# A change to a kernel

A Trainium2 kernel in raw Bass. Each change is traced through the code before it is run; then its result is given, and at the end why.

## The inputs

From the reference program:

~~~python
kernel_name = 'mk_prb_d1_jaxref_r8_b8db9f'
~~~

The reference program's inputs, by name, type and shape:

~~~text
L0_attn_x: float32 [4, 512, 256]
L0_attn_Wq: float32 [256, 256]
L0_attn_Wk: float32 [256, 16]
L0_attn_Wv: float32 [256, 16]
L0_attn_Wo: float32 [256, 256]
L0_attn_bo: float32 [256]
L0_ffn_router_w: float32 [256, 64]
L0_ffn_router_bias: float32 [64]
L0_ffn_wg: float32 [64, 256, 64]
L0_ffn_wu: float32 [64, 256, 64]
L0_ffn_wd: float32 [64, 64, 256]
L0_ffn_swg: float32 [2, 256, 256]
L0_ffn_swu: float32 [2, 256, 256]
L0_ffn_swd: float32 [2, 256, 256]
~~~

## The kernel

This version passes the check below. Parts that the changes do not touch are left out, as marked.

~~~python
import itertools
from contextlib import ExitStack
import numpy as np
import concourse.bass as bass
from concourse import mybir
B, L, D = 4, 512, 256
H, HD = 16, 16
ROT = HD // 4
WINDOW = 64
ROPE_BASE = 10000.0
MASKED = -1.0e9
E, F, TOPK = 64, 64, 4
S, HS = 2, 256
P = 128
NT = B * L // P
TPB = L // P
NC = D // P
QB = P // WINDOW
NBLK = NT * TOPK + E - 1
NQK = (H + 1) * HD
NPROJ = NQK + HD + E
FC = S * HS // P
QPARTS = (0, 0, 0, 1, 1, 2)
KPARTS = (0, 1, 2, 0, 1, 0)
SROWS = len(QPARTS) * HD
MROWS = 2
GT = 2
WE = 2 * NC * F
EPS = 1e-5
def layout_constants():
    pos = np.arange(L, dtype=np.float32)
    inv = np.exp(-np.log(np.float32(ROPE_BASE)) * (np.arange(0, 2 * ROT, 2).astype(np.float32) / np.float32(2 * ROT))).astype(np.float32)
    theta = (pos[:, None] * inv[None, :]).astype(np.float32)
    part = np.arange(P)
    rows = lambda a: np.ascontiguousarray(a.reshape(TPB, P, ROT).transpose(1, 0, 2).reshape(P, TPB * ROT))
    f32 = {
# ... lines 37 to 43 stand in the diff
    }
    q, j = part % WINDOW, np.arange(P)
    band = (j[None, :] > q[:, None]) & (j[None, :] <= q[:, None] + WINDOW)
    first = band & (j[None, :] >= WINDOW)
    top = (part < WINDOW)[:, None]
    cost = lambda ok: np.where(ok, 0.0, MASKED)
    b16 = {
# ... lines 51 to 55 left out
        "spread": np.tile(np.where(top, np.eye(P)[:, :WINDOW], 0.0), (1, H // 2)),
        "before": (part[:, None] < part[None, :]),
        "ones": np.ones((P, P)),
        "ramp": np.tile(np.arange(P), (P, 1)),
    }
    pack = lambda d: ({n: a.shape[1] for n, a in d.items()}, np.concatenate([np.asarray(a, np.float32) for a in d.values()], 1))
    w32, a32 = pack(f32)
# ... lines 63 to 76 stand in the diff
    for n, w in widths.items():
        r[n] = t[:, o:o + w]
        o += w
    return r
# ... lines 81 to 83 left out
    def take(self, n, dt=mybir.dt.float32):
        wide = dt in (mybir.dt.float32, mybir.dt.int32, mybir.dt.uint32)
        words = n if wide else n // 2
        v = self.t[:, self.o:self.o + words]
        self.o += words
        assert self.o <= self.t.shape[1], (self.o, self.t.shape)
        return v if dt == mybir.dt.float32 else v.bitcast(dt)
def build(nc, x, Wq, Wk, Wv, Wo, bo, router_w, router_bias, wg, wu, wd, swg, swu, swd, c32, c16, w32, w16, out):
# ... lines 92 to 98 left out
    psum = ctx.enter_context(nc.psum_tensor("bank", [P, 8 * 512], f32))
    bank = [psum[:, i * 512:(i + 1) * 512] for i in range(8)]
    cf, cb = sb("cf", [P, c32.shape[1]]), sb("cb", [P, c16.shape[1]], bf16)
    xnT = sb("xnT", [P, NC, NT * P])
    wall = sb("wall", [P, E * WE])
    wdn = sb("wdn", [P, E // 2 * D])
    xall = sb("xall", [P, NT * TOPK * D])
    spare = sb("spare", [P, 4864])
    bias_sb = sb("bias_sb", [P, E])
# ... lines 108 to 110 left out
    wslice = sb("wslice", [1, 3, P], i32)
# ... lines 112 to 116 left out
    k32, k16 = columns(cf, w32), columns(cb, w16)
    ident, identb = k32["ident"], k16["identb"]
    sm = Region(small)
    stats = sm.take(TPB * 6).rearrange("p (t s) -> p t s", s=6)
    mv = sm.take(NT * 2).rearrange("p (t s) -> p t s", s=2)
# ... lines 122 to 128 stand in the diff
    brow = sm.take(2 * P)
    diag, onesf = brow[:, 0:P], brow[:, P:2 * P]
    EG = 8
    GW = EG * WE
    x_b = x.rearrange("b (t p) d -> b p t d", p=P)
    xio = Region(wall[:, 6 * GW:])
    x_in = [xio.take(TPB * D).rearrange("p (t d) -> p t d", d=D) for _ in range(B)]
    early = Region(spare)
    x_n = [early.take(TPB * D).rearrange("p (t d) -> p t d", d=D) for _ in range(B)]
    ar = Region(xall)
    qk = ar.take(NT * NQK).rearrange("p (t h d) -> p t h d", h=H + 1, d=HD)
# ... lines 140 to 142 left out
    wproj = ar.take(NC * NPROJ).rearrange("p (c n) -> p c n", c=NC)
# ... lines 144 to 149 left out
    v0 = ar.take(NT * 32).rearrange("p (t d) -> p t d", d=32)
# ... lines 151 to 156 left out
    negmaxT = [ar.take(P, bf16) for _ in range(2)]
    rden = ar.take(H)
    rt = Region(wdn)
    logit = rt.take(NT * E).rearrange("p (t e) -> p t e", e=E)
# ... lines 161 to 167 stand in the diff
    rg = Region(spare)
    wcur = [rg.take(WE) for _ in range(NW)]
    used_up = Region(small)
    xrow = [rg.take(D) for _ in range(NX // 2)] + [used_up.take(D) for _ in range(NX // 2)]
# ... lines 172 to 179 left out
    GN = GT * P
    af = Region(xall)
    wsh = af.take(NC * 2 * S * HS).rearrange("p (c g n f) -> p c g n f", c=NC, g=2, n=S)
    wshd = af.take(FC * D).rearrange("p (k d) -> p k d", k=FC)
    wo_sb = af.take(NC * D).rearrange("p (c d) -> p c d", c=NC)
    bo_sb = af.take(D)
    aT = af.take(NT * NC * P).rearrange("p (t c n) -> p t c n", t=NT, c=NC)
# ... lines 187 to 189 left out
    th, ah = [af.take(GN) for _ in range(2)], [af.take(GN) for _ in range(2)]
    yk = wall[:, 0:NT * TOPK * D].rearrange("p (t k d) -> p t k d", t=NT, k=TOPK)
    out_t = out.rearrange("b (t p) d -> (b t) p d", p=P)
    small_bank = bank[6]
# ... lines 194 to 200 stand in the diff
        for g in range(NT // GT + 1):
            for k in range(FC):
                if g < NT // GT:
                    yield "hidden", g * FC + k
# ... lines 205 to 213 stand in the diff
        done = sum(on_dve(j) == on_dve(i) for j in range(i + 1))
# ... lines 215 to 221 stand in the diff
                pe.wait_ge(sem, n)
        def transpose_x(T):
# ... lines 224 to 244 stand in the diff
            if i == 0:
                pe.wait_ge(s["q_part"], 3 * T + 3)
                pe.wait_ge(s["k_split"], T // TPB + 1)
            if T or i:
                pe.wait_ge(s["q_out"], 2 * T + i)
            o = bank[4][:, :].bitcast(bf16).rearrange("p (h n) -> p h n", n=P)
            for h in range(8):
                ins = pe.transpose(o[0:SROWS, h, :], qtok[T % 2][:, 8 * i + h, :, :].rearrange("p c d -> p (c d)"), identb)
            ins.then_inc(s["q_T"], 1)
            if i == 0:
                small_free()
                pe.transpose(small16[0:SROWS + MROWS, 0:P], ktok[:, T, :], identb).then_inc(s["k_T"], 1)
                small_reader.append((s["k_out"], T + 1))
        def maxima(T, w):
# ... lines 259 to 267 left out
            for e in range(2):
                pe.matmul(bank[e][:, :].rearrange("p (g n) -> p g n", g=4), identb, m, start=True, stop=False,
                          skip_group_check=True)
                for g in range(4):
                    h = 2 * (4 * e + g)
                    ins = pe.matmul(bank[e][:, g * P:(g + 1) * P],
                                    qS[0:SROWS, T % 2, w, h:h + 2, :].rearrange("p g q -> p (g q)"),
                                    kS[0:SROWS, b % 2, at:at + P], start=False, stop=True, skip_group_check=True)
                ins.then_inc(s["by_query"], 1)
        def place(T):
            pe.wait_ge(s["mpart"], 2 * T + 2)
            small_free()
            pe.transpose(small16[0:MROWS * H, 0:P], negmax[T % 2].rearrange("p m n -> p (m n)"),
                         identb).then_inc(s["max_T"], 1)
            small_reader.append((s["max_out"], T + 1))
        def scores(T, w):
            b, t = divmod(T, TPB)
            at = t * P + w * WINDOW
# ... lines 286 to 291 stand in the diff
                    pe.wait_ge(s["exp"], n - 1)
                pe.matmul(bank[2 + e][:, :], m, k16["spread"], start=True, stop=False)
                pe.matmul(bank[2 + e][:, :].rearrange("p (g q) -> p g q", g=8), kS[0:SROWS + MROWS, b % 2, at:at + P],
                          qS[0:SROWS + MROWS, T % 2, w, 8 * e:8 * e + 8, :], start=False,
                          stop=True).then_inc(s["by_key"], 1)
        def weigh(T, w):
            n = QB * T + w
            pe.wait_ge(s["exp"], 2 * n + 2)
# ... lines 300 to 307 left out
            for j in range(4):
                ins = pe.matmul(bank[5][32 * j:32 * j + 32, w * 256:(w + 1) * 256], v,
                                probs[n % 2][:, j * 256:(j + 1) * 256], start=True, stop=True)
            ins.then_inc(s["weighted"], 1)
        def tokens(T):
            pe.wait_ge(s["o_out"], T + 1)
            small_free()
            for g in range(4):
                ins = pe.transpose(small_bank[:, g * P:(g + 1) * P], oT[:, g, :], ident)
            ins.then_inc(s["o_T"], 1)
            small_reader.append((s["a_tok"], T + 1))
        def attention(T):
            pe.wait_ge(s["a_tok"], T + 1)
            for c in range(NC):
# ... lines 322 to 350 stand in the diff
            reader = [None] * len(banks)
            for n, (kind, i) in enumerate(shared_units()):
                o = banks[n % len(banks)]
                if reader[n % len(banks)]:
                    sem, at = reader[n % len(banks)]
                    pe.wait_ge(sem, at)
                if kind == "hidden":
                    g, k = divmod(i, FC)
                    ex, f0 = divmod(k * P, HS)
                    if i == 0:
                        pe.wait_ge(s["wsh"], LOADS["wsh"])
                    for half in range(2):
                        for c in range(NC):
                            ins = pe.matmul(o[:, half * GN:(half + 1) * GN], wsh[:, c, half, ex, f0:f0 + P],
# ... lines 365 to 367 left out
                else:
# ... lines 369 to 377 left out
                    for k in range(FC):
                        ins = pe.matmul(o[:, 0:D], hs[T // GT % 2][:, k, t * P:(t + 1) * P], wshd[:, k, :], start=False,
# ... lines 380 to 382 left out
        def turn(b):
# ... lines 384 to 389 left out
            for c in range(NC):
                ins = pe.transpose(o[:, c * P:(c + 1) * P], xrow[b % NX][:, c::NC], ident)
# ... lines 392 to 398 left out
        def up(i):
# ... lines 400 to 406 left out
            for c in range(NC):
                ins = pe.matmul(bank[1 + i % NB][:, 0:P], wcur[i % NW][:, c * 2 * F:(c + 1) * 2 * F],
# ... lines 409 to 414 left out
        def down(i):
            if i == 0:
                pe.wait_ge(s["aT"], NT)
                pe.wait_ge(s["o_out"], NT)
                pe.wait_ge(s["wdn"], LOADS["wdn"])
            pe.wait_ge(s["h"], i + 1)
            if i >= 2:
                sem, n = y_copied(i - 2)
                pe.wait_ge(sem, n)
            o = pe.snap(down_reg[i // 4 % 2][i % 4], min_val=0, max_val=(E // 2 - 1) * D)
            pe.matmul(y_bank(i), hT[i % NB], wdn[:, bass.ds(o, D)], start=True, stop=True).then_inc(s["down"], 1)
# ... lines 426 to 438 stand in the diff
            if T > 1:
# ... lines 440 to 457 stand in the diff
                stack(T + 1, 1)
# ... lines 459 to 465 stand in the diff
        find_block(0)
        for i in range(NBLK + 4):
            if FIRST <= i < XB:
                turn(i)
# ... lines 470 to 473 left out
            if 1 <= i <= NBLK:
                up(i - 1)
            find_block(i + 1)
        pe.wait_ge(s["q_out"], 2 * NT)
# ... lines 478 to 492 stand in the diff
            act.activation(xnT[:, :, T * P:(T + 1) * P], bank[T % 2][:, 0:D].rearrange("p (c n) -> p c n", c=NC),
# ... lines 494 to 501 stand in the diff
                act.wait_ge(s["q_T"], 2 * (T - 2) + 2)
            for part in range(3):
                yield
                n, first = QPARTS.count(part), QPARTS.index(part)
                if part == 0:
                    act.wait_ge(s["roped"], T + 1)
                else:
                    act.wait_ge(s["q_left"], 2 * T + part)
                source = q if part == 0 else rest[part - 1]
                act.activation(qt[:, :, first:first + n, :], source.unsqueeze(2).to_broadcast([P, H, n, HD]),
                               ACT.Copy).then_inc(s["q_part"], 1)
                if part < 2:
                    yield
# ... lines 515 to 545 left out
        def shared():
# ... lines 547 to 553 left out
        def turn(b):
# ... lines 555 to 563 left out
            act.activation(xall[:, b * D:(b + 1) * D], bank[7 * (b % 2)][:, 0:D], ACT.Copy).then_inc(s["gT_out"], 1)
        def silu(i):
            act.wait_ge(s["up"], i + 1)
            if i >= NB:
                act.wait_ge(s["h"], i - NB + 1)
            act.activation(sg[i % NB][0:F], bank[1 + i % NB][0:F, 0:P], ACT.Silu).then_inc(s["silu"], 1)
        def copy_y(i):
            if on_dve(i):
                return
            act.wait_ge(s["down"], i + 1)
            if i >= NY:
                act.wait_ge(s[f"y{i % NY}"], i // NY * 16)
            act.activation(yb[i % NY], y_bank(i), ACT.Copy).then_inc(s["y_out"], 1)
# ... lines 577 to 596 stand in the diff
        stack(0, 1)
        route = routing()
        for T in range(NT + 2):
            last = 0 < T <= NT
            turning = rotate(T + 2) if T + 2 < NT else iter(())
            next(turning, None)
            next(turning, None)
            if last:
# ... lines 605 to 612 left out
                stack(T + 1, 0)
            next(turning, None)
            next(turning, None)
            if T + 1 < NT:
# ... lines 617 to 622 stand in the diff
            for _ in range(sum(route_at(T))):
                next(route, None)
        for _ in route:
            pass
# ... lines 627 to 633 left out
        shared()
    def vector(dve):
        rs_n = [0]
        def rs(ins):
# ... lines 638 to 668 stand in the diff
            if t == 0 and b >= 2:
                dve.wait_ge(s["by_key"], XT((b - 1) * TPB - 1))
            dve.tensor_copy(kS[0:SROWS + MROWS, b % 2, WINDOW + t * P:WINDOW + (t + 1) * P],
                            small16[0:SROWS + MROWS, 0:P]).then_inc(s["k_out"], 1)
        def maxima(T, w):
            for e in range(2):
                dve.wait_ge(s["by_query"], PER_T * T + 2 * w + e + 1)
# ... lines 676 to 691 left out
        def tokens(T):
            o = small_bank[:, :].rearrange("p (j c) -> p j c", c=2 * HD)
            dve.wait_ge(s["o_T"], T + 1)
            if T:
                dve.wait_ge(s["a_T"], T)
            dve.reciprocal(rden.unsqueeze(2), o[:, :, HD:HD + 1]).then_inc(s["rden"], 1)
            dve.wait_ge(s["rden"], T + 1)
            dve.tensor_tensor(a_tok.rearrange("p (j c) -> p j c", c=HD), o[:, :, 0:HD],
                              rden.unsqueeze(2).to_broadcast([P, H, HD]), ALU.mult).then_inc(s["a_tok"], 1)
        route_n = [0]
        def chain(ins):
            route_n[0] += 1
            ins.then_inc(s["route"], 1)
            dve.wait_ge(s["route"], route_n[0])
        over_tiles = lambda v: v.unsqueeze(1).to_broadcast([P, NT, E])
        over_k = lambda v: v.unsqueeze(2).to_broadcast([P, NT, TOPK])
        def routing():
# ... lines 709 to 716 stand in the diff
                if t % 8 == 7:
                    chain(ins)
                    yield
            for t in range(NT):
                ins = dve.max_index(arg8[:, t, :], top8[:, t, :], biased[:, t, :])
                if t % 8 == 7:
                    chain(ins)
# ... lines 724 to 746 stand in the diff
            dve.wait_ge(s["totals_read"], 1)
            chain(dve.memset(cmp, 1.0))
            chain(dve.tensor_tensor_scan(ends, cmp, total, 0.0, ALU.mult, ALU.add))
# ... lines 750 to 756 stand in the diff
                yield
            dve.wait_ge(s["rank_read"], 2)
            for k in range(TOPK):
                chain(dve.tensor_tensor(product, onehot[:, k], biased, ALU.mult))
# ... lines 761 to 763 left out
            dve.tensor_copy(slot_i[:, :, :], pos_f[:, :, :]).then_inc(s["slots"], 1)
            chain(dve.scalar_tensor_tensor(y_row[:, :, :].rearrange("p t k -> p k t"), pick, float(P),
                                           pos_f[:, :, :].rearrange("p t k -> p k t"), ALU.mult, ALU.add))
            chain(dve.scalar_tensor_tensor(ends, ends, 1.0, k32["ends"], ALU.max, ALU.add))
            chain(dve.tensor_scalar(cmp, ends, k32["row"], None, ALU.is_le))
            chain(dve.tensor_reduce(blk_expert, cmp, AX.X, ALU.add))
            chain(dve.tensor_scalar(blk_expert, blk_expert, float(E - 1), None, ALU.min))
# ... lines 771 to 777 stand in the diff
            chain(dve.tensor_scalar(diag, expert_row, float(E // 2), None, ALU.is_ge))
            chain(dve.tensor_scalar(halfmask[:, :], diag, k32["half"], None, ALU.is_equal))
            chain(dve.scalar_tensor_tensor(onesf, diag, -float(E // 2), expert_row, ALU.mult, ALU.add))
            chain(dve.tensor_scalar(wslice[0:1, 1, :], onesf[0:1, :], float(D), None, ALU.mult))
            chain(dve.scalar_tensor_tensor(diag[0:1, :], expert_row[0:1, :], -1.0, k16["ramp"][0:1, :], ALU.mult, ALU.add))
# ... lines 783 to 788 stand in the diff
            yield
            yield
            dve.wait_ge(s["expo"], 1)
            chain(dve.tensor_reduce(esum, expo, AX.X, ALU.add))
# ... lines 793 to 803 left out
        def hidden(i):
# ... lines 805 to 808 left out
            for half in (slice(0, F), slice(F, P)):
                ins = dve.scalar_tensor_tensor(hT[i % NB][half], u, halfmask[half, i:i + 1], sg[i % NB][0:F],
# ... lines 811 to 819 left out
        def shared():
            banks = [bank[i] for i in (0, 4, 7, 1, 2)]
            for n, (kind, i) in enumerate(shared_units()):
# ... lines 823 to 834 left out
                else:
# ... lines 836 to 838 left out
                    dve.tensor_tensor(acc[:, T, :], acc[:, T, :], o[:, 0:D], ALU.add).then_inc(s["based"], 1)
# ... lines 840 to 842 left out
        def sum_up(T):
            a = acc[:, T, :]
            dve.wait_ge(s["based"], T + 1)
            if T < NT - 1:
                dve.wait_ge(s[f"fetched{T}"], TOPK * 16)
            for k in range(TOPK):
                if T == NT - 1:
                    dve.wait_ge(s[f"last_fetched{k}"], 16)
                if k:
# ... lines 852 to 868 stand in the diff
            steps = route_at(T)
            if T < NT:
                maxima(T, 0)
            if T > 1:
# ... lines 873 to 884 left out
                place(T)
            for _ in range(steps[2]):
                next(route, None)
            for _ in range(steps[3]):
# ... lines 889 to 894 stand in the diff
            if i >= 4:
                copy_y(i - 4)
            if i >= 1:
                hidden(i - 1)
        hidden(NBLK - 1)
        shared()
    def gpsimd(pool):
        pool.memset(v0[:, :, :], 1.0).then_inc(s["v_fill"], 1)
        pool.memset(v1[:, :, :], 1.0).then_inc(s["v_fill"], 1)
        pool.wait_ge(s["v_fill"], 2)
        pool.memset(v1[0:WINDOW, :, 0:HD], 0.0).then_inc(s["v_fill"], 1)
        pool.memset(ktok[:, :, :], 1.0).then_inc(s["fill"], 1)
        for i in range(2):
            pool.memset(kS[:, i, 0:WINDOW], 0.0).then_inc(s["fill"], 1)
        pool.wait_ge(s["fill"], last_fill)
        prep_n = [0]
        def prep(ins):
            prep_n[0] += 1
            ins.then_inc(s["prep"], 1)
# ... lines 914 to 921 stand in the diff
            cs = k32["cos"].rearrange("p (t d) -> p t d", d=ROT)
            sn = k32["sin"].rearrange("p (t d) -> p t d", d=ROT)
            pool.tensor_tensor(krope[0], x1, cs, ALU.mult)
            pool.tensor_tensor(krope[1], x2, sn, ALU.mult)
            pool.tensor_tensor(krope[2], x1, sn, ALU.mult)
            prep(pool.tensor_tensor(krope[3], x2, cs, ALU.mult))
            pool.tensor_tensor(x1, krope[0], krope[1], ALU.subtract)
            prep(pool.tensor_tensor(x2, krope[2], krope[3], ALU.add))
            prep(pool.tensor_scalar(k, k, HD ** -0.5, None, ALU.mult))
            parts = ktok[:, ts, 0:SROWS].rearrange("p t (i d) -> p t i d", d=HD)
            twice = lambda v: v.unsqueeze(2).to_broadcast([P, TPB, 2, HD])
            pool.tensor_copy(parts[:, :, 0:4:3, :], twice(k))
            prep(pool.tensor_copy(parts[:, :, 5, :], k))
            prep(pool.tensor_tensor(krest[0], k, parts[:, :, 5, :], ALU.subtract))
            prep(pool.tensor_copy(parts[:, :, 1:5:3, :], twice(krest[0])))
            prep(pool.tensor_tensor(krest[1], krest[0], parts[:, :, 1, :], ALU.subtract))
            pool.tensor_copy(parts[:, :, 2, :], krest[1]).then_inc(s["k_split"], 1)
        def rotate(T):
            t = T % TPB
            pool.wait_ge(s["proj_qk"], T + 1)
            q, qt = qk[:, T, 0:H, :], qtok[T % 2]
            x12 = q[:, :, 0:2 * ROT].rearrange("p h (i d) -> p h i d", i=2)
            over = lambda v: v[:, t * ROT:(t + 1) * ROT].unsqueeze(1).unsqueeze(1).to_broadcast([P, H, 2, ROT])
            pool.tensor_tensor(rope[0], x12, over(k32["cos"]), ALU.mult)
            prep(pool.tensor_tensor(rope[1], x12, over(k32["sin"]), ALU.mult))
            pool.tensor_tensor(x12[:, :, 0], rope[0][:, :, 0], rope[1][:, :, 1], ALU.subtract)
            pool.tensor_tensor(x12[:, :, 1], rope[0][:, :, 1], rope[1][:, :, 0], ALU.add).then_inc(s["roped"], 1)
            yield
            pool.wait_ge(s["roped"], T + 1)
            for part in range(2):
                pool.wait_ge(s["q_part"], 3 * T + part + 1)
                if part:
                    pool.wait_ge(s["q_left"], 2 * T + 1)
                pool.tensor_tensor(rest[part], q if part == 0 else rest[0], qt[:, :, QPARTS.index(part), :],
                                   ALU.subtract).then_inc(s["q_left"], 1)
# ... lines 957 to 963 stand in the diff
                    pool.indirect_dma_start(out=xs_d, out_offset=bass.IndirectOffsetOnAxis(ap=slot_i[:, T, k:k + 1], axis=0),
                                            in_=x_n[b][:, t, :], in_offset=None).then_inc(s["scattered"], 16)
                    yield
        expert_reg = [ctx.enter_context(pool.register(f"expert{i}")) for i in range(4)]
        def pick_weights(i):
            if i == 0:
                pool.wait_ge(s["wslice"], 1)
                pool.wait_ge(s["scattered"], NT * TOPK * 16)
            if i < E and i % EG == 0:
                pool.wait_ge(s[f"w{i // EG}"], LOADS["w"])
            if i >= NW:
                pool.wait_ge(s["up"], i - NW + 1)
            if i % 4 == 0:
# ... lines 977 to 992 stand in the diff
            for i in range(3):
                next(turning, None)
                next(slots, None)
                if i < 2:
                    next(slots, None)
        for _ in slots:
# ... lines 999 to 1001 left out
        pool.wait_ge(s["weights"], NBLK)
# ... lines 1003 to 1006 left out
        for T in range(NT):
# ... lines 1008 to 1015 left out
                    pool.tensor_tensor(acc[:, T, cols], acc[:, T, cols], bo_sb[:, cols], ALU.add).then_inc(s["begun"], 1)
    def sync(sp):
        for b in range(B):
            sp.dma_start(x_in[b], x_b[b]).then_inc(s[f"x{b}"], 16)
        def load_experts(groups):
            for i in groups:
                es = slice(i * EG, (i + 1) * EG)
                for g, w in enumerate((wg, wu)):
                    src = w[es].rearrange("e (p c) f -> p c e f", c=NC)
                    for c in range(NC):
                        n = (2 * c + g) * F
                        sp.dma_start(wall_v[:, es, n:n + F], src[:, c]).then_inc(s[f"w{i}"], 16)
                        yield
        sp.wait_ge(s["wproj"], LOADS["wproj"])
        sp.wait_ge(s["c16"], 16)
# ... lines 1031 to 1037 stand in the diff
            sp.dma_start(v1[0:WINDOW, b * TPB + 1:(b + 1) * TPB, 0:HD],
                         v0[WINDOW:P, b * TPB:(b + 1) * TPB - 1, 0:HD]).then_inc(s[f"v1_{b}"], 16)
        def load_down():
            for j in range(0, E // 2, EG):
                for h in range(2):
                    e = h * E // 2 + j
                    sp.dma_start(wdn_v[h * F:(h + 1) * F, j:j + EG], wd[e:e + EG].rearrange("j f d -> f j d")).then_inc(s["wdn"], 16)
                    yield
        def place(T):
            sp.wait_ge(s["max_out"], T + 1)
            if T >= 2:
                sp.wait_ge(s["by_key"], XT(T - 2))
            for i in range(MROWS):
                dst = qS[SROWS + i:SROWS + i + 1, T % 2, :, :, :].rearrange("o w (g i) q -> o (w g) (i q)", i=2)
                sp.dma_start(dst, negmaxT[T % 2][i * H:(i + 1) * H, :]).then_inc(s[f"placed{T % 2}"], 16)
        def store_aT(T):
            sp.wait_ge(s["aT"], T + 1)
            sp.dma_start(aT_d[T], aTb[T % 2].rearrange("p c n -> p (c n)")).then_inc(s[f"aT_stored{T % 2}"], 16)
        def load_block(b):
            if b == 0:
                sp.wait_ge(s["scattered"], NT * TOPK * 16)
                sp.wait_ge(s["gate"], 1)
# ... lines 1060 to 1066 stand in the diff
            if T == DOWN_AT:
                sp.wait_ge(s["gate"], 1)
# ... lines 1069 to 1074 stand in the diff
                for b in range(NX):
                    load_block(b)
            if T > 1:
                store_aT(T - 2)
        def store_y(i):
            sem, n = y_copied(i)
            sp.wait_ge(sem, n)
            sp.dma_start(y_d[i * P:(i + 1) * P, :], yb[i % NY]).then_inc(s[f"y{i % NY}"], 16)
        def load_late():
            sp.wait_ge(s["up"], LATE_AT)
# ... lines 1085 to 1107 left out
        for _ in late:
# ... lines 1109 to 1111 left out
        for b in range(B):
            ts = slice(b * TPB, (b + 1) * TPB)
# ... lines 1114 to 1116 left out
        for T in range(NT):
# ... lines 1118 to 1131 left out
    (w32, c32), (w16, c16) = layout_constants()
# ... lines 1133 to 1140 left out
~~~

## The check

Each version is built for the chip and then run in the instruction-level simulator with its race detector on. The run must end, and the outputs must be finite and agree with the reference within bounds. A version can fail by a data race, a semaphore race, a deadlock, NaN or inf, wrong values, a read of memory that it has not written, or a refusal by the build. The simulator fills memory that was never written with NaN and refuses most reads of bytes that still belong to an earlier tile.

## Change 1, to the kernel above

~~~diff
--- before.py
+++ after.py
@@ -37,7 +37,6 @@
         "ident": np.eye(P),
         "cos": rows(np.cos(theta)),
         "sin": rows(np.sin(theta)),
-        "experts": np.tile(np.arange(E), (P, 1)),
         "ends": np.tile(P * np.arange(E), (P, 1)),
         "row": P * part[:, None],
         "half": (part // F)[:, None],
@@ -63,14 +62,14 @@
     w16, a16 = pack(b16)
     return (w32, a32), (w16, (a16.view(np.uint32) >> 16).astype(np.uint16))
 SEMAPHORES = (
-    "x0 x1 x2 x3 c32 wproj c16 bias scattered wsh wshd wo v1_0 v1_1 v1_2 v1_3 placed0 placed1 bo aT_stored0 aT_stored1 "
+    "x0 x1 x2 x3 c32 router wproj c16 bias scattered wsh wshd wo v1_0 v1_1 v1_2 v1_3 placed0 placed1 bo aT_stored0 aT_stored1 "
     "w0 w1 w2 w3 w4 w5 w6 w7 wdn aT_back0 aT_back1 aT_back2 aT_back3 acc0 acc1 acc2 acc3 xrow0 xrow1 xrow2 xrow3 xrow4 xrow5 xrow6 xrow7 y0 y1 y2 y3 y4 y5 out "
-    "x_T proj q_T k_T by_query max_T by_key weighted o_T a_T shared projected g_T up down "
+    "x_T logits proj q_T k_T by_query max_T by_key weighted o_T a_T shared projected g_T up down "
     "totals ranked expert_row "
-    "root xT_out proj_qk expo q_part q_out exp o_out aT th gT_out silu y_out "
-    "stats moments var rs normed logit proj_v route earlier totals_read rank_read slots "
+    "root xT_out logit proj_qk expo q_part q_out exp o_out aT th gT_out silu y_out "
+    "stats moments var scaled rs normed proj_v biased route member totals_read rank_read slots "
     "diag wslice shifted gate k_out max mpart max_out rden a_tok ah hs h y_out_dve based sum "
-    "v_fill fill prep roped k_split q_left weights begun "
+    "v_fill fill normed_pool prep roped k_split q_left weights begun "
 ).split() + [f"fetched{T}" for T in range(NT - 1)] + [f"last_fetched{k}" for k in range(TOPK)]
 def columns(t, widths):
     r, o = {}, 0
@@ -122,7 +121,7 @@
     var, rstd, newt = sm.take(NT), sm.take(NT), sm.take(NT)
     top8 = sm.take(NT * 8).rearrange("p (t k) -> p t k", k=8)
     arg8 = sm.take(NT * 8, u32).rearrange("p (t k) -> p t k", k=8)
-    pick = sm.take(TOPK * NT).rearrange("p (k t) -> p k t", k=TOPK)
+    pick = sm.take(TOPK * NT, bf16).rearrange("p (k t) -> p k t", k=TOPK)
     total, ends, starts, cmp = sm.take(E), sm.take(E), sm.take(E), sm.take(E)
     blk_expert, unread = sm.take(1), sm.take(1)
     esum, emax = sm.take(NT), sm.take(NT)
@@ -161,7 +160,6 @@
     biased = rt.take(NT * E).rearrange("p (t e) -> p t e", e=E)
     onehot = rt.take(TOPK * NT * E, bf16).rearrange("p (k t e) -> p k t e", k=TOPK, e=E)
     member = rt.take(NT * E, bf16).rearrange("p (t e) -> p t e", e=E)
-    earlier = rt.take((NT + 1) * E, bf16).rearrange("p (t e) -> p t e", e=E)
     product = rt.take(NT * E).rearrange("p (t e) -> p t e", e=E)
     expo = biased
     NX, NB, NY, NW = 8, 3, 6, 4
@@ -194,7 +192,7 @@
     small16 = small_bank[:, :].bitcast(bf16)
     rows = lambda w: w.rearrange("(p c) n -> p c n", c=NC)
     PER_T = QB * 2
-    LOADS = {"wproj": 4 * 16, "wsh": 2 * S * 16, "wo": 4 * 16, "w": 2 * NC * 16, "wdn": E // EG * 16}
+    LOADS = {"wproj": 3 * 16, "wsh": 2 * S * 16, "wo": 4 * 16, "w": 2 * NC * 16, "wdn": E // EG * 16}
     XT = lambda T: (T + 1) * PER_T
     last_fill = 1 + 2
     def shared_units():
@@ -205,9 +203,15 @@
                 if g and k % 2:
                     yield "project", (g - 1) * GT + k // 2
     FIRST = 4
-    ROUTE = ((2, 2, 2, 2, 1), (2, 2, 2, 1, 3), (2, 2, 2, 1, 1), (1, 0, 0, 0, 1))
+    ROUTE = ((2, 2, 2, 2, 2), (2, 2, 2, 1, 2), (2, 2, 2, 1, 1), (1, 0, 0, 0, 1))
     route_at = lambda T: ROUTE[T] if T < len(ROUTE) else (1, 0, 1, 0, 0)
-    SLOTS_AT = 27
+    MEMBERS_AT, SLOTS_AT = 10, 22
+    NORM = ((0,), (1,), (2, 3))
+    def normed(T):
+        b, t = divmod(T, TPB)
+        return (s["normed"], 2 * b + t + 1) if t < 2 else (s["normed_pool"], 2 * b + t - 1)
+    PROJECT = 6
+    proj_bank = lambda T: bank[(4, 5, 6, 7, 5)[T] if T < 5 else 7]
     on_dve = lambda i: i < XB and i % 3 == 2
     N_Y_ACT = sum(not on_dve(i) for i in range(NBLK))
     def y_copied(i):
@@ -215,7 +219,10 @@
         return (s["y_out_dve"] if on_dve(i) else s["y_out"]), done
     y_bank = lambda i: bank[5 + i % 2][:, 0:D]
     def tensor(pe):
-        small_reader = []
+        small_reader, wide_reader = [], []
+        def wide_free():
+            for sem, n in wide_reader[-1]:
+                pe.wait_ge(sem, n)
         def small_free():
             if small_reader:
                 sem, n = small_reader[-1]
@@ -224,21 +231,36 @@
             b, t = divmod(T, TPB)
             if T == 0:
                 pe.wait_ge(s["c32"], 16)
-            pe.wait_ge(s["normed"], T + 1)
+            pe.wait_ge(*normed(T))
             if T >= 2:
                 pe.wait_ge(s["xT_out"], T - 1)
             pe.transpose(bank[T % 2][:, 0:P], x_n[b][:, t, 0::NC], ident)
             pe.transpose(bank[T % 2][:, P:2 * P], x_n[b][:, t, 1::NC], ident).then_inc(s["x_T"], 1)
+        def logits(T):
+            if T == 0:
+                pe.wait_ge(s["router"], 16)
+            pe.wait_ge(s["xT_out"], T + 1)
+            for c in range(NC):
+                ins = pe.matmul(bank[2 + T // 8][:, T % 8 * E:(T % 8 + 1) * E], xnT[:, c, T * P:(T + 1) * P],
+                                wproj[:, c, NQK + HD:], start=c == 0, stop=c == NC - 1)
+            ins.then_inc(s["logits"], 1)
         def project(T):
             if T == 0:
                 pe.wait_ge(s["wproj"], LOADS["wproj"])
-            pe.wait_ge(s["xT_out"], T + 1)
-            if T >= 4:
-                pe.wait_ge(s["proj_v"], T - 3)
-            o = bank[2 + T % 4][:, 0:NPROJ]
-            ts = slice(T * P, (T + 1) * P)
-            pe.matmul(o, xnT[:, 0, ts], wproj[:, 0, :], start=True, stop=False)
-            pe.matmul(o, xnT[:, 1, ts], wproj[:, 1, :], start=False, stop=True).then_inc(s["proj"], 1)
+            if T == 4:
+                pe.wait_ge(s["proj_qk"], 2)
+                pe.wait_ge(s["proj_v"], 2)
+            if T == 5:
+                pe.wait_ge(s["proj_qk"], 4)
+                pe.wait_ge(s["proj_v"], 4)
+            if T > 5:
+                wide_free()
+            for c in range(NC):
+                ins = pe.matmul(proj_bank(T)[:, 0:NQK + HD], xnT[:, c, T * P:(T + 1) * P], wproj[:, c, 0:NQK + HD],
+                                start=c == 0, stop=c == NC - 1)
+            ins.then_inc(s["proj"], 1)
+            if T >= 5:
+                wide_reader.append(((s["proj_qk"], T + 1), (s["proj_v"], T + 1)))
         def stack(T, i):
             if T == 0 and i == 0:
                 pe.wait_ge(s["c16"], 16)
@@ -286,6 +308,9 @@
             if w == 0:
                 pe.wait_ge(s[f"placed{T % 2}"], (T // 2 + 1) * MROWS * 16)
             m = k16["maskT_first" if t == 0 and w == 0 else "maskT"]
+            if T == 0 and w == 0:
+                pe.wait_ge(s["biased"], 2)
+                pe.wait_ge(s["logit"], 2)
             for e in range(2):
                 n = PER_T * T + 2 * w + e
                 if n >= 2:
@@ -322,29 +347,37 @@
                 ins = pe.transpose(small_bank[:, c * P:(c + 1) * P], a_tok[:, c * P:(c + 1) * P], ident)
             ins.then_inc(s["a_T"], 1)
             small_reader.append((s["aT"], T + 1))
+        def rank(i):
+            wide_free()
+            ranks = bank[7][:, :].rearrange("p (t e) -> p t e", e=E)
+            for t in range(8):
+                pe.matmul(ranks[:, t, :], k16["before"], member[:, 8 * i + t, :], start=True, stop=False, skip_group_check=True)
+            for t in range(8 * i + 7):
+                first = max(t + 1 - 8 * i, 0)
+                ins = pe.matmul(ranks[:, first:, :], k16["ones"], member[:, t, :].unsqueeze(1).to_broadcast([P, 8 - first, E]),
+                                start=False, stop=t == 8 * i + 6, skip_group_check=True)
+            ins.then_inc(s["ranked"], 1)
+            wide_reader.append(((s["rank_read"], i + 1),))
         def routing():
-            for _ in range(16):
+            for _ in range(MEMBERS_AT - 1):
                 yield
-            pe.wait_ge(s["earlier"], 1)
+            pe.wait_ge(s["member"], 1)
             small_free()
-            pe.matmul(small_bank[:, 0:E], k16["ones"], earlier[:, NT, :], start=True, stop=True).then_inc(s["totals"], 1)
+            for t in range(NT):
+                ins = pe.matmul(small_bank[:, 0:E], k16["ones"], member[:, t, :], start=t == 0, stop=t == NT - 1)
+            ins.then_inc(s["totals"], 1)
             small_reader.append((s["totals_read"], 1))
-            yield
-            for i in range(2):
-                small_free()
-                ranks = small_bank[:, :].rearrange("p (t e) -> p t e", e=E)
-                for t in range(8 * i, 8 * i + 8):
-                    pe.matmul(ranks[:, t % 8, :], k16["before"], member[:, t, :], start=True, stop=False)
-                    ins = pe.matmul(ranks[:, t % 8, :], k16["ones"], earlier[:, t, :], start=False, stop=True)
-                ins.then_inc(s["ranked"], 1)
-                small_reader.append((s["rank_read"], i + 1))
+            rank(0)
+            yield
+            yield
+            rank(1)
+            yield
+            for _ in range(SLOTS_AT - MEMBERS_AT - 3):
                 yield
-            for _ in range(2 * TOPK + 1):
-                yield
-            small_free()
+            wide_free()
             pe.wait_ge(s["diag"], 1)
-            pe.matmul(small_bank[:, 0:P], onesf, diag, start=True, stop=True).then_inc(s["expert_row"], 1)
-            small_reader.append((s["wslice"], 1))
+            pe.matmul(bank[7][:, 0:P], onesf, diag, start=True, stop=True).then_inc(s["expert_row"], 1)
+            wide_reader.append(((s["wslice"], 1),))
             yield
         def shared():
             banks = [bank[i] for i in (0, 4, 7, 1, 2)]
@@ -426,13 +459,19 @@
         for T in range(NT):
             transpose_x(T)
             if T >= 1:
-                project(T - 1)
-        project(NT - 1)
-        pe.wait_ge(s["proj_v"], NT)
+                logits(T - 1)
+            if 2 <= T < 6:
+                project(T - 2)
+        logits(NT - 1)
+        project(4)
+        project(5)
+        pe.wait_ge(s["proj_qk"], 4)
+        pe.wait_ge(s["proj_v"], 4)
         stack(0, 0)
         stack(0, 1)
         route = routing()
         for T in range(NT + 2):
+            steps = route_at(T)
             last = 0 < T <= NT
             if T < NT:
                 maxima(T, 0)
@@ -440,18 +479,26 @@
                 tokens(T - 2)
             if last:
                 scores(T - 1, 0)
+            for _ in range(steps[0]):
+                next(route, None)
             if T < NT:
                 maxima(T, 1)
             if T > 1:
                 attention(T - 2)
             if last:
                 scores(T - 1, 1)
+            for _ in range(steps[1]):
+                next(route, None)
             if T + 1 < NT:
                 stack(T + 1, 0)
             if last:
                 weigh(T - 1, 0)
             if T < NT:
                 place(T)
+            for _ in range(steps[2]):
+                next(route, None)
+            if T + PROJECT < NT:
+                project(T + PROJECT)
             if last:
                 weigh(T - 1, 1)
             if T + 1 < NT:
@@ -459,7 +506,7 @@
             if T >= NT:
                 for b in range(2 * (T - NT), 2 * (T - NT) + 2):
                     turn(b)
-            for _ in range(sum(route_at(T))):
+            for _ in range(steps[3] + steps[4]):
                 next(route, None)
         for _ in route:
             pass
@@ -478,15 +525,16 @@
         shared()
     def scalar(act):
         act.dma_start(cf[:, :], c32).then_inc(s["c32"], 16)
+        act.dma_start(wproj[:, :, NQK + HD:], rows(router_w)).then_inc(s["router"], 16)
         col = 0
-        for w, n in ((Wq, H * HD), (Wk, HD), (Wv, HD), (router_w, E)):
+        for w, n in ((Wq, H * HD), (Wk, HD), (Wv, HD)):
             act.dma_start(wproj[:, :, col:col + n], rows(w)).then_inc(s["wproj"], 16)
             col += n
         act.dma_start(cb[:, :].bitcast(mybir.dt.uint16), c16).then_inc(s["c16"], 16)
         act.dma_start(bias_sb[:, :], router_bias.partition_broadcast(P)).then_inc(s["bias"], 16)
-        def root(b):
-            ts = slice(b * TPB, (b + 1) * TPB)
-            act.wait_ge(s["var"], b + 1)
+        def root(n):
+            ts = slice(NORM[n][0] * TPB, (NORM[n][-1] + 1) * TPB)
+            act.wait_ge(s["var"], n + 1)
             act.activation(newt[:, ts], var[:, ts], ACT.Sqrt).then_inc(s["root"], 1)
         def copy_xT(T):
             act.wait_ge(s["x_T"], T + 1)
@@ -494,8 +542,11 @@
                            ACT.Copy).then_inc(s["xT_out"], 1)
         def copy_qk(T):
             act.wait_ge(s["proj"], T + 1)
-            act.activation(qk[:, T].rearrange("p h d -> p (h d)"), bank[2 + T % 4][:, 0:NQK],
-                           ACT.Copy).then_inc(s["proj_qk"], 1)
+            act.activation(qk[:, T].rearrange("p h d -> p (h d)"), proj_bank(T)[:, 0:NQK], ACT.Copy).then_inc(s["proj_qk"], 1)
+        def copy_logits(i):
+            act.wait_ge(s["logits"], 8 * i + 8)
+            act.activation(logit[:, 8 * i:8 * i + 8, :], bank[2 + i][:, :].rearrange("p (t e) -> p t e", e=E),
+                           ACT.Copy).then_inc(s["logit"], 1)
         def rotate(T):
             q, qt = qk[:, T, 0:H, :], qtok[T % 2]
             if T >= 2:
@@ -577,20 +628,22 @@
         act.wait_ge(s["v_fill"], 3)
         act.activation(unread, v0[:, 0, 0:1], ACT.Sqrt)
         root(0)
-        ahead = iter(())
+        ahead = itertools.chain(rotate(0), rotate(1))
+        next(ahead)
         for T in range(NT):
             copy_xT(T)
             if T == 1:
                 root(1)
-            if T >= 1:
-                copy_qk(T - 1)
-            if T == 1:
+            if T == 5:
                 root(2)
-            elif T == 5:
-                root(3)
-                ahead = itertools.chain(rotate(0), rotate(1))
-            next(ahead, None)
-        copy_qk(NT - 1)
+            if 3 <= T < 7:
+                copy_qk(T - 3)
+            if T == 9:
+                next(ahead)
+        for i in range(2):
+            copy_logits(i)
+        for T in range(4, PROJECT):
+            copy_qk(T)
         for _ in ahead:
             pass
         stack(0, 0)
@@ -617,6 +670,8 @@
                 stack(T + 1, 1)
             if last:
                 output(T - 1)
+            if T + PROJECT < NT:
+                copy_qk(T + PROJECT)
             if T >= NT:
                 for b in range(2 * (T - NT), 2 * (T - NT) + 2):
                     turn(b)
@@ -638,31 +693,34 @@
             rs_n[0] += 1
             ins.then_inc(s["rs"], 1)
             dve.wait_ge(s["rs"], rs_n[0])
-        def normalize(b):
+        def moments(b):
             dve.wait_ge(s[f"x{b}"], 16)
-            ts = slice(b * TPB, (b + 1) * TPB)
             for t in range(TPB):
                 dve.bn_stats(stats[:, t, :], x_in[b][:, t, :]).then_inc(s["stats"], 1)
             for t in range(TPB):
                 dve.wait_ge(s["stats"], b * TPB + t + 1)
                 dve.bn_aggr(mv[:, b * TPB + t, :], stats[:, t, :]).then_inc(s["moments"], 1)
-            dve.wait_ge(s["moments"], (b + 1) * TPB)
+        def variance(n):
+            ts = slice(NORM[n][0] * TPB, (NORM[n][-1] + 1) * TPB)
+            dve.wait_ge(s["moments"], ts.stop)
             dve.tensor_scalar(var[:, ts], mv[:, ts, 1], EPS, None, ALU.add).then_inc(s["var"], 1)
-            dve.wait_ge(s["root"], b + 1)
+        def scale(n):
+            ts = slice(NORM[n][0] * TPB, (NORM[n][-1] + 1) * TPB)
+            dve.wait_ge(s["root"], n + 1)
             rs(dve.reciprocal(rstd[:, ts], newt[:, ts]))
             rs(dve.tensor_tensor(newt[:, ts], rstd[:, ts], rstd[:, ts], ALU.mult))
             rs(dve.tensor_tensor(newt[:, ts], newt[:, ts], var[:, ts], ALU.mult))
             rs(dve.tensor_scalar(newt[:, ts], newt[:, ts], -0.5, 1.5, ALU.mult, ALU.add))
-            rs(dve.tensor_tensor(rstd[:, ts], rstd[:, ts], newt[:, ts], ALU.mult))
-            for t in range(TPB):
+            dve.tensor_tensor(rstd[:, ts], rstd[:, ts], newt[:, ts], ALU.mult).then_inc(s["scaled"], 1)
+        def normalize(b, n):
+            dve.wait_ge(s["scaled"], n + 1)
+            for t in range(2):
                 T = b * TPB + t
                 dve.tensor_scalar(x_n[b][:, t, :], x_in[b][:, t, :], mv[:, T, 0:1], rstd[:, T:T + 1],
                                   ALU.subtract, ALU.mult).then_inc(s["normed"], 1)
-        def copy_projected(T):
-            o = bank[2 + T % 4]
-            dve.wait_ge(s["proj_qk"], T + 1)
-            dve.tensor_copy(logit[:, T, :], o[:, NQK + HD:NPROJ]).then_inc(s["logit"], 1)
-            dve.tensor_copy(v0[:, T, 0:HD], o[:, NQK:NQK + HD]).then_inc(s["proj_v"], 1)
+        def copy_v(T):
+            dve.wait_ge(s["proj"], T + 1)
+            dve.tensor_copy(v0[:, T, 0:HD], proj_bank(T)[:, NQK:NQK + HD]).then_inc(s["proj_v"], 1)
         def stack(T):
             b, t = divmod(T, TPB)
             dve.wait_ge(s["k_T"], T + 1)
@@ -709,8 +767,12 @@
             dve.wait_ge(s["bias"], 16)
             dve.wait_ge(s["c32"], 16)
             dve.wait_ge(s["c16"], 16)
-            dve.wait_ge(s["logit"], NT)
-            chain(dve.tensor_tensor(biased, logit, over_tiles(bias_sb[:, :]), ALU.add))
+            for i in range(2):
+                ts = slice(8 * i, 8 * i + 8)
+                dve.wait_ge(s["logits"], ts.stop)
+                dve.tensor_tensor(biased[:, ts, :], bank[2 + i][:, :].rearrange("p (t e) -> p t e", e=E),
+                                  bias_sb[:, :].unsqueeze(1).to_broadcast([P, 8, E]), ALU.add).then_inc(s["biased"], 1)
+            dve.wait_ge(s["biased"], 2)
             yield
             for t in range(NT):
                 ins = dve.max(top8[:, t, :], biased[:, t, :])
@@ -724,23 +786,12 @@
                     yield
             chain(dve.tensor_copy(pick, arg8[:, :, 0:TOPK].rearrange("p t k -> p k t")))
             for k in range(TOPK):
-                chain(dve.tensor_tensor(onehot[:, k], over_tiles(k32["experts"]),
+                chain(dve.tensor_tensor(onehot[:, k], over_tiles(k16["ramp"][:, 0:E]),
                                         pick[:, k, :].unsqueeze(2).to_broadcast([P, NT, E]), ALU.is_equal))
                 yield
             chain(dve.tensor_tensor(member, onehot[:, 0], onehot[:, 1], ALU.add))
             chain(dve.tensor_tensor(member, member, onehot[:, 2], ALU.add))
-            yield
-            chain(dve.tensor_tensor(member, member, onehot[:, 3], ALU.add))
-            chain(dve.memset(earlier[:, 0, :], 0.0))
-            yield
-            for t in range(NT):
-                ins = dve.tensor_tensor(earlier[:, t + 1, :], earlier[:, t, :], member[:, t, :], ALU.add)
-                if t < NT - 1:
-                    chain(ins)
-                else:
-                    ins.then_inc(s["earlier"], 1)
-                if t % 4 == 3:
-                    yield
+            dve.tensor_tensor(member, member, onehot[:, 3], ALU.add).then_inc(s["member"], 1)
             yield
             dve.wait_ge(s["totals"], 1)
             dve.tensor_copy(total, small_bank[:, 0:E]).then_inc(s["totals_read"], 1)
@@ -750,7 +801,7 @@
             chain(dve.tensor_tensor(starts, ends, total, ALU.subtract))
             yield
             for i in range(2):
-                ranks = small_bank[:, :].rearrange("p (t e) -> p t e", e=E)
+                ranks = bank[7][:, :].rearrange("p (t e) -> p t e", e=E)
                 dve.wait_ge(s["ranked"], i + 1)
                 dve.tensor_tensor(biased[:, 8 * i:8 * i + 8, :], ranks,
                                   starts.unsqueeze(1).to_broadcast([P, 8, E]), ALU.add).then_inc(s["rank_read"], 1)
@@ -771,7 +822,7 @@
             chain(dve.tensor_scalar(diag, ident, blk_expert, None, ALU.mult))
             dve.memset(onesf, 1.0).then_inc(s["diag"], 1)
             yield
-            expert_row = small_bank[:, 0:P]
+            expert_row = bank[7][:, 0:P]
             dve.wait_ge(s["expert_row"], 1)
             dve.wait_ge(s["diag"], 1)
             chain(dve.tensor_scalar(wslice[0:1, 0, :], expert_row[0:1, :], float(WE), None, ALU.mult))
@@ -783,6 +834,7 @@
             chain(dve.tensor_scalar(diag[0:1, :], diag[0:1, :], float(NT * TOPK - 1), None, ALU.min))
             dve.tensor_scalar(wslice[0:1, 2, :], diag[0:1, :], float(D), None, ALU.mult).then_inc(s["wslice"], 1)
             yield
+            dve.wait_ge(s["logit"], 2)
             chain(dve.tensor_reduce(emax, logit, AX.X, ALU.max))
             dve.tensor_tensor(expo, logit, emax.unsqueeze(2).to_broadcast([P, NT, E]),
                               ALU.subtract).then_inc(s["shifted"], 1)
@@ -852,17 +904,22 @@
                     dve.wait_ge(s["sum"], TOPK * T + k)
                 dve.scalar_tensor_tensor(a, yk[:, T, k, :], gate[:, T, k:k + 1], a, ALU.mult,
                                          ALU.add).then_inc(s["sum"], 1)
-        normalize(0)
-        for T in range(NT):
-            if T == 1:
-                normalize(1)
-            if T >= 1:
-                copy_projected(T - 1)
-            if T == 1:
-                normalize(2)
-            elif T == 5:
-                normalize(3)
-        copy_projected(NT - 1)
+        moments(0)
+        variance(0)
+        moments(1)
+        scale(0)
+        normalize(0, 0)
+        variance(1)
+        moments(2)
+        scale(1)
+        moments(3)
+        variance(2)
+        normalize(1, 1)
+        scale(2)
+        normalize(2, 2)
+        normalize(3, 2)
+        for T in range(PROJECT):
+            copy_v(T)
         stack(0)
         route = routing()
         for T in range(NT + 2):
@@ -889,6 +946,8 @@
                 next(route, None)
             for _ in range(steps[4]):
                 next(route, None)
+            if T + PROJECT < NT:
+                copy_v(T + PROJECT)
         for _ in route:
             pass
         for i in range(NBLK):
@@ -914,8 +973,6 @@
             pool.wait_ge(s["prep"], prep_n[0])
         def prepare_k(b):
             ts = slice(b * TPB, (b + 1) * TPB)
-            if b == 0:
-                pool.wait_ge(s["c32"], 16)
             pool.wait_ge(s["proj_qk"], (b + 1) * TPB)
             k = qk[:, ts, H, :]
             x1, x2 = k[:, :, 0:ROT], k[:, :, ROT:2 * ROT]
@@ -957,7 +1014,8 @@
                 yield
         def scatter():
             pool.wait_ge(s["slots"], 1)
-            pool.wait_ge(s["normed"], NT)
+            pool.wait_ge(s["normed"], NT // 2)
+            pool.wait_ge(s["normed_pool"], NT // 2)
             for T in range(NT):
                 b, t = divmod(T, TPB)
                 for k in range(TOPK):
@@ -977,16 +1035,30 @@
                 pool.load(expert_reg, wslice[0:1, 0, i:i + 4])
             o = pool.snap(expert_reg[i % 4], min_val=0, max_val=(E - 1) * WE)
             pool.tensor_copy(wcur[i % NW], wall[:, bass.ds(o, WE)]).then_inc(s["weights"], 1)
+        def normalize(b, n):
+            pool.wait_ge(s["scaled"], n + 1)
+            for t in range(2, TPB):
+                T = b * TPB + t
+                pool.tensor_scalar(x_n[b][:, t, :], x_in[b][:, t, :], mv[:, T, 0:1], rstd[:, T:T + 1],
+                                   ALU.subtract, ALU.mult).then_inc(s["normed_pool"], 1)
+        pool.wait_ge(s["c32"], 16)
+        normalize(0, 0)
+        normalize(1, 1)
+        first = rotate(0)
+        next(first)
+        normalize(2, 2)
+        normalize(3, 2)
         prepare_k(0)
-        for T in range(2):
-            for _ in rotate(T):
-                pass
-        for b in range(1, B):
-            prepare_k(b)
+        for _ in first:
+            pass
+        for _ in rotate(1):
+            pass
         slots = iter(())
         for T in range(NT + 2):
             if T == 3:
                 slots = scatter()
+            if T % TPB == 2 and T + 2 < NT:
+                prepare_k(T // TPB + 1)
             turning = rotate(T + 2) if T + 2 < NT else iter(())
             if T + 2 >= NT and T < NT:
                 pool.wait_ge(s["by_query"], XT(T - 1))
@@ -1031,7 +1103,7 @@
         for _ in load_experts(range(4)):
             pass
         sp.wait_ge(s["v_fill"], 3)
-        for b in range(B):
+        def load_v1(b):
             ts = slice(b * TPB, (b + 1) * TPB)
             sp.wait_ge(s["proj_v"], (b + 1) * TPB)
             sp.dma_start(v1[WINDOW:P, ts, 0:HD], v0[0:WINDOW, ts, 0:HD]).then_inc(s[f"v1_{b}"], 16)
@@ -1060,7 +1132,9 @@
             if b >= NX:
                 sp.wait_ge(s["g_T"], b - NX + 1)
             sp.dma_start(xrow[b % NX], xs_d[b * P:(b + 1) * P, :]).then_inc(s[f"xrow{b % NX}"], 16)
-        sp.wait_ge(s["normed"], NT)
+        sp.wait_ge(s["normed"], NT // 2)
+        sp.wait_ge(s["normed_pool"], NT // 2)
+        load_v1(0)
         loads = load_experts(range(4, EG))
         DOWN_AT = 10
         for T in range(NT + 2):
@@ -1069,6 +1143,8 @@
                 loads = load_down()
             if T < NT:
                 place(T)
+            if T % TPB == 2 and T + 2 < NT:
+                load_v1(T // TPB + 1)
             next(loads, None)
             next(loads, None)
             if T == NT - 1:
~~~

### Trace

**Step 1. Hunks in order.**
- Constants: "experts" is dropped from the f32 pack. New semaphores are router, logits, scaled, biased, member and normed_pool; `earlier` goes.
- `pick` becomes bf16; the `earlier` buffer is removed.
- LOADS["wproj"] drops to 3*16. ROUTE and SLOTS_AT=22 have new values; MEMBERS_AT=10, NORM, `normed`, PROJECT and `proj_bank` are new.
- PE: `wide_reader`/`wide_free`; `logits` in banks 2 and 3; `project` in banks 4, 5, 6, 7, 5, then 7; waits before the first `scores`; `rank` and the expert row move to bank 7; totals sum `member`.
- PE main loop: projections from 6 on, and the routing steps, are interleaved.
- ACT: separate router load, three roots, `copy_qk`, `copy_logits`.
- DVE: moments, variance, scale and half of normalize; `copy_v` without a proj_qk wait; `biased` read straight from PSUM; new member chain.
- Pool: the other half of normalize, later `prepare_k`. SP: `load_v1` spread over the loop.

**Step 2. Norm split.** NORM gives slices 0:4, 4:8 and 8:16. `variance(2)` waits moments >= 16, after `moments(3)`. Scaled reaches 1, 2, 3. DVE normalizes t=0,1 and Pool t=2,3. For T=6 (b=1, t=2) PE waits normed_pool >= 3, the third Pool increment; for T=13 it waits normed >= 8. Both counts match. `x_in` and `x_n` are SBUF, legal for Pool.

**Step 3. Weights and constants.** The router goes to columns `NQK + HD:` under its own semaphore, and `logits(0)` waits router >= 16. The other three loads fill 0:288 and add to 48 = LOADS["wproj"]. The removed "experts" is replaced by `k16["ramp"][:, 0:E]`, whose values 0..63 are exact in bf16; `routing` waits c16. `pick` in bf16 also holds only 0..63, and the comparison is exact.

**Step 4. Projection banks.** Tiles 0..5 use banks 4, 5, 6, 7, 5, 7. `project(4)` overwrites tile 1 and waits proj_qk and proj_v >= 2. `project(5)` overwrites tile 3 and waits both >= 4. Bank 4 is first reused by `stack(0, 0)` after both reach 4, which also covers bank 6. `project(6)` goes through `wide_free` with counts 6. Does bank 5 clear before `weigh(0, 0)`? It waits exp >= 2; that ACT work follows `copy_qk(4)` in ACT's strict FIFO, and needs the DVE maxima that follow `copy_v(4)`. The omitted lines 300 to 307 may add a wait. No overwrite is visible.

**Step 5. Two readers of one bank.** Before, DVE's `copy_projected` waited `s["proj_qk"]`, so ACT had finished its read. Now `copy_v` waits only `s["proj"]`, as does `copy_qk`. For tile 0 ACT reads bank 4 columns 0:272 and DVE reads 272:288, with nothing between. `copy_logits(i)` and the `biased` add likewise both read bank 2+i after the same logits count. The Trainium skill's PSUM page says ScalarE and VectorE reads in one bank and quadrant collide even at disjoint columns. So this is an exposure to a bank conflict on the chip. Whether the race detector reports two reads is not shown by any printed line, and ACT and DVE must also overlap in time. It stays open as a possible B.

**Step 6. Logits banks against scores.** Each logits group is closed (`start=c == 0, stop=c == NC - 1`) before the next 64 columns start, so a later start clears only bits of finished groups. DVE waits logits >= 8 or 16, so PE has left that bank. `scores(0, 0)` waits biased >= 2 and logit >= 2 before writing banks 2 and 3. Closed.

**Step 7. Totals.** Sixteen matmuls accumulate into small_bank columns 0:64, start at t=0 and stop at t=15, in one uninterrupted group after member >= 1. Counts of 0/1 sums are exact in fp32. Good.

**Step 8. Rank, by hand.** First loop, all eight trips on bank 7:
`pe.matmul(ranks[:, t, :], k16["before"], member[:, 8 * i + t, :], start=True, stop=False, skip_group_check=True)`.
Trip t=0 writes columns 0:64 and sets their bits. Trip t=1 has `start=True` as well. By the Trainium skill's PSUM page a starting matmul clears the written-bits of the whole 2 KiB bank in the quadrants it writes, while leaving the data. So after t=1 only columns 64:128 have bits; after t=7 only columns 448:512 do.

Second loop for i=0, t=0: `first = max(0 + 1 - 0, 0)` = 1, so the `ones` matmul with `start=False` covers columns 64:512. Columns 64:448 have clear bits and are overwritten: the `before` product of tiles 1 to 6 is lost. Columns 448:512 add correctly. Later trips t=1..6 accumulate on the overwritten values. Tile 0 keeps its data since nothing touches it again.

For i=1 the loop runs t=0..14. At t=0 `first` is 0 and columns 0:512 are covered: columns 0:448 are overwritten, so tiles 8 to 14 lose their `before` term. Tile 15 is right.

Is this the same as `maxima`? There a single starting matmul covers the full bank and the rest have `start=False`, so all bits are set. The removed rank code finished each tile's pair before the next start. Here eight groups are open together. All eight carry `skip_group_check=True`.

**Step 9. Consequence.** The lost term is the rank of a token among its own 128-token tile for the same expert. Thirteen of sixteen tiles then give every token that chose one expert in that tile the same position `starts + earlier tiles`. On the chip the scatter sends several tokens to one row of `xs_d`, where one lands, and the later y-row lookup returns that row to all of them. The positions are smaller than the true ones, so they stay in bounds, and each row later looked up was written by some token. The results are finite and belong to other tokens.

**Step 10. Routing order.** DVE yields nine times before the member step: 1 + 2 + 2 + 4. PE yields MEMBERS_AT - 1 = 9 times and waits member on its tenth trip; ROUTE[0] sums to 10. `rank(0)` waits project(6)'s readers, proj_qk and proj_v >= 7; DVE issues `copy_v(6)` right after its T=0 steps, with no need of rank. `rank(1)` waits rank_read >= 1, met on DVE's twelfth trip. Expert row is PE trip 9+1+1+1+9+1 = 22 and waits diag; DVE's yields there are partly omitted, so that count cannot be closed, but no cycle is visible.

**Step 11. Rest.** SP's `load_v1(T // TPB + 1)` at T=2 waits proj_v >= 8. `project(7)` is issued at PE T=1 and `copy_v(7)` at DVE T=1, so it is met. Pool's `prepare_k(1)` at T=2 waits proj_qk >= 8, from `copy_qk(7)` at ACT T=1. Both close.

**Step 12. Weighing.** The rank fault holds on every schedule, since PE matmuls run in program order and the bits follow. The unsynchronised ACT and DVE reads come earlier but need overlap and a detector that counts reads. The forecast is wrong values from lost within-tile ranks, with a bank conflict as second candidate.

Verdict before the run: it gives wrong values (chance of passing: 10 in 100).

### Result

The version failed with a data race.

~~~text
PsumBankConflict: PSUM bank conflict (core 0): DVE READ(bank) and the earlier Activation READ(bank) both use PSUM bank 6, partitions 0-31, and nothing orders them: the earlier instruction is Activation instruction #20 and engine DVE is only synchronized with Activation instructions through #19.
Prior Instruction I-6124 : ACT Activation wait:S[s_proj]>=3 out=[dt.float32@xall_set+544:[[16384, 128], [1, 272]]] in=[dt.float32@bank_set+3072:[[4096, 128], [1, 272]], 0, 1, 0] func=ActivationFunctionType.Copy  update:S[s_proj_qk]++1
Current Instruction I-7641 : DVE TensorCopy wait:S[s_proj]>=3 out=[dt.float32@xall_set+11024:[[16384, 128], [1, 16]]] in=[dt.float32@bank_set+3344:[[4096, 128], [1, 16]]]  update:S[s_proj_v]++1
~~~

## Trying a fix

The message has ACT `copy_qk(2)` reading bank 6 at byte 3072, 272 columns, and DVE `copy_v(2)` reading 16 columns at 3344, each after only `s_proj>=3`. The added line `dve.wait_ge(s["proj"], T + 1)` replaced the old wait for `proj_qk`, so nothing orders the two reads. Step 5 of the trace saw this pair and its twin: `copy_logits(i)` and the `biased` add both read bank 2 + i. The repair here lets one reader finish first. ACT never waits for DVE in those copies, so DVE waits for `proj_qk` and `logit`, which also imply that PE has finished. Step 8 found a second fault in `rank`: eight `start=True` matmuls in bank 7 each clear the others' written-bits. Here one starting matmul over all eight tiles is to open the bank.

~~~diff
--- before.py
+++ after.py
@@ -351,6 +351,5 @@
             wide_free()
             ranks = bank[7][:, :].rearrange("p (t e) -> p t e", e=E)
-            for t in range(8):
-                pe.matmul(ranks[:, t, :], k16["before"], member[:, 8 * i + t, :], start=True, stop=False, skip_group_check=True)
+            pe.matmul(ranks, k16["before"], member[:, 8 * i:8 * i + 8, :], start=True, stop=False, skip_group_check=True)
             for t in range(8 * i + 7):
                 first = max(t + 1 - 8 * i, 0)
@@ -720,5 +719,5 @@
                                   ALU.subtract, ALU.mult).then_inc(s["normed"], 1)
         def copy_v(T):
-            dve.wait_ge(s["proj"], T + 1)
+            dve.wait_ge(s["proj_qk"], T + 1)
             dve.tensor_copy(v0[:, T, 0:HD], proj_bank(T)[:, NQK:NQK + HD]).then_inc(s["proj_v"], 1)
         def stack(T):
@@ -770,5 +769,5 @@
             for i in range(2):
                 ts = slice(8 * i, 8 * i + 8)
-                dve.wait_ge(s["logits"], ts.stop)
+                dve.wait_ge(s["logit"], i + 1)
                 dve.tensor_tensor(biased[:, ts, :], bank[2 + i][:, :].rearrange("p (t e) -> p t e", e=E),
                                   bias_sb[:, :].unsqueeze(1).to_broadcast([P, 8, E]), ALU.add).then_inc(s["biased"], 1)
~~~

Both pairs of reads now run ACT first, and the 512-column start sets every bit before the `ones` matmuls add. The new waits add no visible cycle: `copy_qk(T + 6)` and `copy_v(T + 6)` end the same loop trip, and `copy_logits` needs only PE. The risks are left-out waits in ACT's loop, the count of DVE trips before `diag`, and the space that `pick` gave up. A pass is likelier than not. Chance of passing: 77 in 100.

The patched version passed the check.

The passing run confirms that the patch as a whole clears the reported conflict; the `logit` wait and the `rank` hunk were not tested alone, and nothing ran on a chip. It cures the fault by real order, giving up only the overlap of the two reads of a projection tile. The printed waits already put `copy_logits` before the `biased` add: DVE's `stack(0)` waits for `k_T`, PE raises that only after `q_part` has reached 3, and ACT makes the third of those increments after both calls of `copy_logits`. So the `logit` wait mends no missing order. Two slips: "at byte 3072" should be fp32 element 3072, 6 × 512; and `copy_qk(T + 6)` does not end ACT's trip, since `for _ in range(sum(route_at(T))):` follows.

## Why change 1 failed

The Trainium skill's PSUM page gives the deciding rule: reads by two engines in one bank and quadrant collide, disjoint columns included, with an error and mostly wrong data. Before change 1, `copy_projected` held the `proj_qk` wait, and `logit` and `biased` did not both read PSUM. On a chip, harm comes whenever two such reads overlap in time.

The trace in hindsight. Step 5 found the pair, cited the skill page's rule that reads at disjoint columns collide, and then left it open: "Whether the race detector reports two reads is not shown by any printed line". Its example and its twin were wrong, though. ACT issues `copy_qk(0)` and `copy_qk(1)` before `root(2)`, and DVE waits for that root in `scale(2)` before any `copy_v`, so tiles 0 and 1 are ordered, and the message names tile 2. The `biased` add is ordered after `copy_logits` through `q_part` and `k_T`. The check's text names a data race, and by the page's rule two engines' reads in one bank and quadrant collide when they meet, which nothing prevents if they are unordered; that was enough to forecast a failure at this step. The demand that the two "must also overlap in time" concerns the chip; the message asks only for an ordering.

Step 12 then ranked the rank fault first because it holds on every schedule. The missing order between `copy_qk` and `copy_v` was just as certain for tiles 2 to 5, and there both copies come before the first `rank(0)`, which waits for `member`. It is met first.

Step 4 checked only overwrites of the projection banks, not the two readers. Steps 8 and 9 describe a second fault that the failing run did not reach; the patched version does not have it, since one starting matmul now covers all of bank 7. Step 9's claim that the results would be finite was not established: tokens that share a position leave other rows of `xs_d` without a write, and `load_block` reads whole blocks of `xs_d`, not only the rows that are looked up.

To carry over. When a change removes a wait between two engines that read the same PSUM bank, look for another chain of waits that orders the reads. If there is none and they share a quadrant, treat them as a conflict even at disjoint columns, and rank it against other faults by when it is met.
